# A change to a kernel

A Trainium2 kernel in raw Bass. Each change is traced through the code before it is run; then its result is given, and at the end why.

## The inputs

From the reference program:

~~~python
kernel_name = 'mk_gnn_resnorm_d4_gnn_r16_9fa0d0'
~~~

The reference program's inputs, by name, type and shape:

~~~text
x: float32 [6250, 64]
src: int32 [206250]
dst: int32 [206250]
edge_attr_64: float32 [206250, 64]
L0_gnn_W: float32 [64, 64]
L0_gnn_b: float32 [64]
L0_gnn_gamma: float32 [64]
L0_gnn_beta: float32 [64]
L1_gnn_Kv2v: float32 [4, 64, 64]
L1_gnn_Ke2v: float32 [4, 64, 64]
L1_gnn_Vv2v: float32 [4, 64, 64]
L1_gnn_Ve2v: float32 [4, 64, 64]
L1_gnn_Wu: float32 [4, 128, 128]
L1_gnn_bu: float32 [4, 128]
L1_gnn_ln_g: float32 [4, 128]
L1_gnn_ln_b: float32 [4, 128]
L1_gnn_Wm: float32 [4, 128, 64]
L1_gnn_bm: float32 [4, 64]
L1_gnn_mln_g: float32 [4, 64]
L1_gnn_mln_b: float32 [4, 64]
L1_gnn_Wc: float32 [256, 64]
L1_gnn_bc: float32 [64]
L1_gnn_bn_g: float32 [64]
L1_gnn_bn_b: float32 [64]
L2_gnn_W: float32 [64, 64]
L2_gnn_b: float32 [64]
L3_gnn_beta: float32 [1]
~~~

## The kernel

This version passes the check below. Parts that the changes do not touch are left out, as marked.

~~~python
from contextlib import ExitStack
import concourse.bass as bass
from concourse import mybir
F32 = mybir.dt.float32
BF16 = mybir.dt.bfloat16
I32 = mybir.dt.int32
ALU = mybir.AluOpType
ACT = mybir.ActivationFunctionType
AX = mybir.AxisListType.X
DVE = mybir.EngineType.DVE
PE = mybir.EngineType.PE
P = 128
N = 6250
E = 206250
D = 64
H = 4
G = 4
U = 4
T = -(-E // (P * U * G)) * U * G
NG = T // G
NBK = NG // U
NC = -(-N // P)
NP = NC * P
WIN = P
NW = NP + G * WIN
RUN = 256
RUNS = T * P // RUN
EDGES = NC + 1
PART = 10
NB = 7
BC = NC // NB
ROW1 = D + H * D
PAIR = D + 2 * H * D
SUM3 = D + 1
EPS = 1e-5
EPS1 = 128 * EPS
EPS_NORM = 1e-12
NBLK = -(-NP // 512)
TC = [min(P, T - i) for i in range(0, T, P)]
S = 8
R = T // S
SU = 4
KEY = 13
DUP = 256.0
DD = 7
CH_N = 392
GRP = 4 * CH_N
HALF = 2 * GRP
SLOTS = 4
NU = -(-NC // 2)
W_N = 448
WIDE = 2 * W_N
NQ = NP // WIDE
ASLOTS = 4
XB = 4
BIG = 1.0e30
ARENA = 26112
MAGIC = float(0x5F3759DF)
assert NBK % 2 == 1 and NC == NB * BC and EDGES % PART == 0
assert T == S * R and R % SU == 2 and NP == 2 * HALF and NP == NQ * WIDE and N + S <= NP and N < 1 << KEY
def steps(eng, body, n, first, last=0, u=U, spare=0):
    for g in range(first):
        body(g, g // u, g % u, False)
    with eng.Fori(first // u, (n - spare) // u) as k:
        for s in range(u):
            body(u * k + s, k, s, True)
    for g in range(n - spare, n + last):
        body(g, g // u, g % u, False)
def after(eng, semaphore, value):
    if not isinstance(value, int) or value > 0:
        eng.wait_ge(semaphore, value)
def gnn(nc, a, out):
    ctx = ExitStack()
    with ctx:
        def sb(name, shape, dt=F32):
            return ctx.enter_context(nc.sbuf_tensor(name, shape, dt))
        def sem(name):
            return ctx.enter_context(nc.semaphore(name))
        def dram(name, shape, dt=F32):
            return nc.dram_tensor(name, shape, dt, kind="Internal").ap()
# ... lines 81 to 88 left out
        acc = sb("acc", [P, 2, NW])
# ... lines 90 to 117 left out
        mg = sb("mg", [P, H * D])
# ... lines 119 to 143 left out
        def view(words, shape, parts=(0, P), dt=F32):
            at = arena[parts[0]:parts[1], top[0]:top[0] + words]
            top[0] += words
            at = at if dt == F32 else at.bitcast(dt)
            if len(shape) > 1:
                names = "abcde"[:len(shape)]
                at = at.rearrange(f"p ({' '.join(names)}) -> p {' '.join(names)}",
                                  **dict(zip(names, shape)))
            return at
# ... lines 153 to 189 left out
        both = arena[:, 0:NP]
# ... lines 191 to 194 left out
        nh_t = view(NP, [NP])
        shift_b = view(NP // 2, [NP // 2]).bitcast(BF16)
        nh_b = view(NU * P, [NU, P])
        far_w = [arena[:, top[0] + i * WIDE:top[0] + (i + 1) * WIDE].bitcast(BF16).rearrange(
            "p (a n) -> p a n", a=2) for i in range(2)]
        expo = [view(WIDE, [2, W_N]) for _ in range(XB)]
        den_e, den_o = view(WIDE, [WIDE]), view(WIDE, [WIDE])
        nh_two = arena[:, top[0] - 6 * WIDE:top[0] - 6 * WIDE + 2 * NC * D].rearrange("p (c a d) -> p c a d", a=2, d=D)
        top[0] = ARENA - ASLOTS * 2 * WIDE
        assert nh_two.shape[0] == P and 2 * NC * D <= ARENA - ASLOTS * 2 * WIDE - (NP + NP // 2 + NU * P)
        blk_a = [view(2 * WIDE, [2, WIDE]) for _ in range(ASLOTS)]
        top[0] = 2 * G * WIN
        pair = [view(G * PAIR, [G, PAIR]) for _ in range(U)]
# ... lines 208 to 212 left out
        o_sb = [view(G * H * D, [G * H, D]) for _ in range(2)]
# ... lines 214 to 223 left out
        psum = ctx.enter_context(nc.psum_tensor("psum", [P, 8, 512], F32))
# ... lines 225 to 257 left out
            def __init__(self, tag, slots):
                self.blk_in = [sem(f"blk_in{tag}_{i}") for i in range(slots)]
                self.used = sem(f"blk_used{tag}")
                self.sums = sem(f"half_sums{tag}")
                self.taken = sem(f"half_taken{tag}")
# ... lines 263 to 266 left out
        m_peak = sem("m_peak")
        x_in = [sem(f"adj_x_in{i}") for i in range(ASLOTS)]
        x_dots = sem("x_dots")
        x_exp = sem("x_exp")
        x_prob = sem("x_prob")
        x_used = sem("x_used")
        x_even = sem("x_den_even")
        x_odd = sem("x_den_odd")
        x_merged = sem("x_merged")
        x_sums = sem("x_sums")
        x_taken = sem("x_taken")
        idx_ready = sem("idx_ready1")
        dst_ready = sem("dst_ready1")
        kv_in = [sem(f"kv_in{s}") for s in range(U)]
# ... lines 281 to 292 left out
        chain1 = sem("chain1")
# ... lines 294 to 299 left out
        gm_ready = sem("gm_ready")
        o_done = sem("o_done")
        o_taken = sem("o_taken")
        chain2 = sem("chain2")
        sums1 = sem("sums1")
        added1 = sem("added1")
        y_affine = sem("y_affine")
        msg_ready = sem("msg_ready")
        CH = 15
        C2 = 1
        block = ctx.enter_context(nc.Block())
        loads = [
            (dst_t[:, :], a["dst_t"]),
            (base_b, a["dst_t"][0:1, :].to_broadcast([P, T])), (fm, a["x_t"]),
            (src_t[:, :], a["src_t"]),
            (xn, a["x"].rearrange("(p c) d -> p c d", c=NC)),
# ... lines 316 to 322 left out
        ALL_IN = 16 * len(loads)
# ... lines 324 to 334 left out
        def bases(engine, tiles):
            _, regs = nc.values_load_multi_w_load_instructions(
                tiles, engines=(engine,), min_val=0, max_val=N,
                skip_runtime_bounds_check_because="destinations are nodes")
            return regs
        def stream_heads(engine):
            return [bases(engine, dst_t[0:1, j * R:j * R + 1])[0] for j in range(1, S)]
        key_runs = key_lin.rearrange("(j r e) -> r j e", j=S, r=R)
        def strided(t):
            return t.rearrange("p (j r) -> p j r", j=S)
        def sides(u):
            return range(min(2, NC - 2 * u))
        def rows_of(side):
            return slice(side * D, (side + 1) * D)
        def span(q, i):
            return slice(q * WIDE + i * W_N, q * WIDE + (i + 1) * W_N)
        def halves_of(half, i):
            return slice(half * HALF + i * CH_N, half * HALF + (i + 1) * CH_N)
        def group_bases(engine, g):
            first = dst_t[0:1, bass.ds(g * G, U * G)].rearrange("p (u t) -> p u t", t=G)[:, :, 0]
            return bases(engine, first)
        def block_offsets(engine, g):
            _, regs = nc.values_load_multi_w_load_instructions(
                offs[0:1, bass.ds(g * G, U * G)], engines=(engine,), min_val=0, max_val=(G - 1) * WIN,
                skip_runtime_bounds_check_because="every node has an edge, so a tile begins at most a window on")
            return regs
        @block.vector
        def _(dve):
            V = nc.vector
            def link(ins, mark=None):
                vcount[0] += 1
                ins.then_inc(dve_step, 1)
                dve.wait_ge(dve_step, vcount[0])
                if mark:
                    marks[mark] = vcount[0]
            def act_done(name):
                dve.wait_ge(act_step, act_number[name])
            def wide(v):
                return v.unsqueeze(2).to_broadcast([P, NC, D])
            def rows_norm(dst, src, spare, name):
                total, mean = small[:, 0:NC], dn[:, :]
                link(V.tensor_reduce(total, src, AX, ALU.add))
                link(V.tensor_scalar(mean, total, 1.0 / D, None, ALU.mult))
                link(V.tensor_tensor(src, src, wide(mean), ALU.subtract))
                link(V.tensor_tensor(spare, src, src, ALU.mult))
                link(V.tensor_reduce(total, spare, AX, ALU.add))
                link(V.tensor_scalar(total, total, 1.0 / D, EPS, ALU.mult, ALU.add), mark=name)
                act_done(name)
                link(V.reciprocal(mean, total))
                link(V.tensor_tensor(dst, src, wide(mean), ALU.mult), mark=name + "_out")
            def bn_vectors(name, gamma, beta, src):
                sizes = [(i, min(512, N - i)) for i in range(0, N, 512)]
                for j, (i, n) in enumerate(sizes):
                    link(V.bn_stats(bn_out[0:D, j, :], src[:, i:i + n]))
                mean, var = small[0:D, 50:51], small[0:D, 51:52]
                scale, shift_ = small[0:D, 54:55], small[0:D, 56:57]
                link(V.bn_aggr(small[0:D, 50:52], bn_out[0:D, 0:len(sizes), :].rearrange("p a b -> p (a b)")))
                link(V.tensor_scalar(var, var, EPS, None, ALU.add), mark=name)
                act_done(name)
                link(V.reciprocal(small[0:D, 53:54], var))
                link(V.tensor_tensor(scale, small[0:D, 53:54], gamma, ALU.mult))
                link(V.tensor_tensor(small[0:D, 55:56], scale, mean, ALU.mult))
                link(V.tensor_tensor(shift_, beta, small[0:D, 55:56], ALU.subtract), mark=name + "_vec")
                return scale, shift_
            def evict(name, *ops):
                for b in range(NB):
                    dve.wait_ge(pe_batch, pe_number[name, b])
                    for op in ops:
                        link(op(slice(b * BC, (b + 1) * BC), node_ps[b % 2]), mark=f"{name}{b}")
            def spaced(ps, n):
                return ps[:, 0:BC * P].rearrange("p (c d) -> p c d", c=BC)[:, :, 0:n]
            def one_hot(dst, g):
                return V.tensor_tensor(
                    dst, rel[:, bass.ds(g * G, G)].unsqueeze(2).to_broadcast([P, G, WIN]),
                    iota_f[:, :].unsqueeze(1).to_broadcast([P, G, WIN]), ALU.is_equal)
# ... lines 410 to 423 left out
            def count(values, n, c, counts):
                vcount[0] += 1
                V.tensor_scalar(below[c % PART][:, 0:n], values, node_f[:, c:c + 1], 0.0, ALU.is_le, ALU.add,
                                accum_out=counts[:, c:c + 1]).then_inc(dve_step, 1)
# ... lines 428 to 494 left out
            def hot(g, k, s):
                after(dve, hot_kept[s % 2], 16 * (2 * k + s // 2))
                one_hot(hot_out[s % 2], g).then_inc(hot_made, 1)
# ... lines 498 to 526 left out
            def take_halves(d, to):
                for half in range(2):
                    for i in range(8):
                        dve.wait_ge(d.sums, 16 * half + 8 + i + 1)
                        link(V.tensor_copy(to[:, halves_of(half, i)], psum[:, i, 0:CH_N]))
                        dve.sem_inc(d.taken, 1)
            def add_heads(at_, mark):
                for j, head in enumerate(stream_heads(DVE)):
                    own = at_[:, bass.ds(head, 1)]
                    link(V.tensor_tensor(own, own, at_[:, N + 1 + j:N + 2 + j], ALU.add), mark=mark)
            take_halves(dense0, both)
            add_heads(both, "heads0")
            for half in range(2):
                dve.wait_ge(pe_batch, pe_number["fold0", half])
                own = acc[0:D, 0, half * HALF:(half + 1) * HALF].rearrange("p (i n) -> p i n", n=CH_N)
                link(V.tensor_tensor(own, own, psum[0:D, :, 0:CH_N], ALU.add), mark=f"fold0{half}")
# ... lines 543 to 563 left out
            Q = G * H
            def halves(p):
                return p.rearrange("p t (a n) -> p t a n", a=2)
            def product(k, s):
                z = s % 2
                dve.wait_ge(kv_in[s], 64 * (k + 1))
                dve.wait_ge(keys_in[s], 16 * (k + 1))
                dve.wait_ge(q_in[z], 64 * (2 * k + s // 2 + 1))
                V.tensor_tensor(halves(pair[s][:, :, D:PAIR]), halves(pair[s][:, :, D:PAIR]),
                                q[z].unsqueeze(2).to_broadcast([P, G, 2, H * D]), ALU.mult).then_inc(products, 1)
            held = []
            def sweep1(i, k, s, inside):
                now = [inside or 0 <= i - lag < NG for lag in range(5)]
                z, odd = s % 2, (s + 1) % 2
                if now[4] and s == 0:
                    held[:] = group_bases(DVE, i - 4)
                def stats(t):
                    for h in range(H):
                        V.bn_stats(st[:, t * H + h, :], halves(pair[s][:, :, D:PAIR])[:, t, :, h * D:(h + 1) * D]
                                   ).then_inc(stats1, 1)
                def gate_m(h):
                    dve.wait_ge(m_done, H * (i - 1) + h + 1)
                    dve.wait_ge(gated, H * (i - 1) + h + 1)
                    V.scalar_tensor_tensor(gm[odd][:, h, :, :].rearrange("p t n -> p (t n)"),
                                           psum[:, 4 + h % 2, :], cols[:, 0, h:h + 1],
                                           gate[:, h % 2, :], ALU.add, ALU.mult).then_inc(gm_ready, 1)
                def add():
                    dve.wait_ge(sums1, 2 * (i - 3))
                    after(dve, added1, i - 4)
                    own = acc[:, :, bass.ds(held[s], G * WIN)]
                    V.tensor_tensor(own, own, psum[:, 0:2, :], ALU.add).then_inc(added1, 1)
                if now[0]:
                    after(dve, chain1, i * CH)
                    dve.wait_ge(products, i + 1)
                    stats(0)
                    stats(1)
                if now[1]:
                    after(dve, o_done, 2 * (i - 2))
                    gate_m(0)
                if now[0]:
                    stats(2)
                    stats(3)
                if now[1]:
                    gate_m(1)
                if now[4]:
                    dve.wait_ge(y_affine, 2 * (i - 3))
                    after(dve, sums1, 2 * (i - 5))
                    V.scalar_tensor_tensor(msg[z], y[z], 0.01, y[z], ALU.mult, ALU.max).then_inc(msg_ready, 1)
                n = [0]
                def small_step(ins):
                    ins.then_inc(chain1, 1)
                    n[0] += 1
                def settle():
                    dve.wait_ge(chain1, i * CH + n[0])
                if now[0]:
                    dve.wait_ge(stats1, Q * (i + 1))
# ... lines 620 to 650 left out
                assert n[0] == CH
                if now[1]:
                    gate_m(2)
                if inside or i + 1 < NG:
                    product(k + (s + 1) // U, (s + 1) % U)
                if now[3]:
                    V.tensor_tensor(y[odd], o_sb[odd], root[:, Q:2 * Q].unsqueeze(2).to_broadcast([P, Q, D]),
                                    ALU.mult).then_inc(chain2, 1)
                if now[1]:
                    gate_m(3)
                if now[4]:
                    add()
            product(0, 0)
            steps(dve, sweep1, NG, 8, 4, spare=U)
            dve.wait_ge(added1, NG)
            act_done(f"fm{NBLK - 1}")
            dve.wait_ge(xn_in, 16)
            scale, shift_ = bn_vectors("bn1", vecs[:, 4:5], vecs[:, 5:6], fm)
            link(V.tensor_scalar(fm, fm, scale, shift_, ALU.mult, ALU.add))
            link(V.scalar_tensor_tensor(fm, fm, 0.01, fm, ALU.mult, ALU.max), mark="y1_f")
            evict("y1_n", lambda c, ps: V.tensor_tensor(xa[:, c, :], spaced(ps, D), xn[:, c, :], ALU.add))
            link(V.tensor_tensor(xa, xa, xn, ALU.add))
# ... lines 673 to 707 left out
            for n in range(NU * NQ):
# ... lines 709 to 713 left out
                V.tensor_tensor(own, own, psum[:, 4 * b:4 * b + 4, 0:W_N].rearrange("p (i a) n -> p a i n", a=2)[:, 0:z],
                                ALU.max).then_inc(m_peak, 1)
            dve.wait_ge(m_peak, NU * NQ)
            link(V.tensor_tensor(peak, peak, acc[:, 1, 0:NP], ALU.max))
            for j, head in enumerate(heads):
# ... lines 719 to 734 left out
            def prob(n):
                m, i = n // 2, n % 2
                z = len(sides(m % NU))
                if i == 0:
                    dve.wait_ge(x_in[m % ASLOTS], 16 * (m // ASLOTS + 1))
                dve.wait_ge(x_exp, n + 1)
                own = expo[n % XB][:, 0:z, :]
                V.scalar_tensor_tensor(own, own, BIG, blk_a[m % ASLOTS][:, 0:z, i * W_N:(i + 1) * W_N],
                                       ALU.min, ALU.mult).then_inc(x_prob, 1)
            def sum_odd(n):
                m, i = n // 2, n % 2
                u, w = m % NU, m // NU
                if 2 * u + 1 == NC:
                    dve.wait_ge(x_odd, n)
                    dve.sem_inc(x_odd, 1)
                else:
                    dve.wait_ge(x_prob, n + 1)
                    own, new = den_o[:, i * W_N:(i + 1) * W_N], expo[n % XB][:, 1, :]
                    if u == 0:
                        after(dve, x_merged, w)
                        V.tensor_copy(own, new).then_inc(x_odd, 1)
                    else:
                        dve.wait_ge(x_odd, n - 1)
                        V.tensor_tensor(own, own, new, ALU.add).then_inc(x_odd, 1)
                if u == NU - 1 and i == 1:
                    dve.wait_ge(x_odd, n + 1)
                    dve.wait_ge(x_even, n + 1)
                    V.tensor_tensor(acc[:, 1, w * WIDE:(w + 1) * WIDE], den_e, den_o, ALU.add).then_inc(x_merged, 1)
            last = 2 * NU * NQ
            for n in range(last):
                prob(n)
                if n >= 1:
                    sum_odd(n - 1)
            sum_odd(last - 1)
            dve.wait_ge(x_taken, NQ)
            dve.wait_ge(x_merged, NQ)
            add_heads(acc[:, 1, 0:NP], "den3")
            add_heads(acc[:, 0, 0:NP], "heads3")
            for b in range(NB):
                dve.wait_ge(pe_batch, pe_number["y3_n", b])
# ... lines 775 to 783 left out
        def _(act):
            A = nc.scalar
            def dve_done(mark):
                act.wait_ge(dve_step, marks[mark])
            def root(mark, v):
                dve_done(mark)
                A.activation(v, v, ACT.Sqrt).then_inc(act_step, 1)
            root("deg", dn[:, :])
            dve_done("dinv")
            A.dma_start(dinv_flat.rearrange("(p c) -> p c", c=NC), dn[:, :]).then_inc(dinv_out, 16)
            act.wait_ge(dinv_out, 16)
            A.dma_start(dinv_cols, dinv_flat.rearrange("(o n) -> o n", o=1).to_broadcast([D, NP])).then_inc(dinv_in, 16)
            dve_done("bm_parts")
            for i in range(3):
# ... lines 798 to 802 left out
            A.dma_start(key_lin[full:T * P].rearrange("(t e) -> t e", e=P), turned[0:TC[-1], T // P, :]).then_inc(lin_out, 16)
            act.wait_ge(lin_out, 32)
            for r in range(2):
                A.dma_start(key_rows[r], key_runs[r:r + 1].to_broadcast([P, S, P])).then_inc(rows_in[r], 16)
            def keys_out(g, k, s, inside):
                z = s % 2
                after(act, keys_kept[z], 16 * (2 * k + s // 2))
                for j in range(2):
                    act.wait_ge(keys0_done, 2 * g + j + 1)
                    A.activation(keys0[z][:, 2 * j * H * D:2 * (j + 1) * H * D], psum[:, 2 + 2 * z + j, :],
                                 ACT.Copy).then_inc(keys0_out, 1)
            steps(act, keys_out, NG, U)
            root("bn0", small[0:D, 51:52])
            dve_done("bn0_vec")
            A.activation(fm, fm, ACT.Relu, bias=small[0:D, 56:57], scale=small[0:D, 54:55]).then_inc(act_step, 1)
            root("ln0", small[:, 0:NC])
            dve_done("sweep1")
            def sweep1(i, k, s, inside):
                now = [inside or 0 <= i - lag < NG for lag in range(3)]
                z, odd = s % 2, (s + 1) % 2
                def norm(g, slot, z, h):
                    after(act, alpha_t, H * g + h - 1)
                    for t in range(G):
                        at_ = pair[slot][:, t, D:PAIR].rearrange("p (a n) -> p a n", a=2)[:, :, h * D:(h + 1) * D]
                        to = normal[h % 2][:, t, :].rearrange("p (a d) -> p a d", a=2)
                        n = t * H + h
                        A.activation(to, at_, ACT.Identity, bias=shift[z][:, n:n + 1],
                                     scale=rstd[z][:, n:n + 1]).then_inc(normed, 1)
                def sigmoid(h):
                    act.wait_ge(alpha_t, H * (i - 1) + h + 1)
                    after(act, gm_ready, H * (i - 1) + h - 1)
                    A.activation(gate[:, h % 2, :], psum[:, 2 + h % 2, :], ACT.Sigmoid,
                                 bias=cols[:, 2, h:h + 1], scale=cols[:, 1, h:h + 1]).then_inc(gated, 1)
                def take_o(j):
                    act.wait_ge(o_done, 2 * (i - 2) + j + 1)
                    pair = slice(2 * j * H, 2 * (j + 1) * H)
                    ps = psum[:, 6, :].rearrange("p (q d) -> p q d", d=D)
                    A.activation(o_sq[z][:, pair, 0:D], ps, ACT.Square, scale=(P / D) ** 0.5)
                    A.activation(o_sb[z][:, pair, :], ps, ACT.Copy).then_inc(o_taken, 1)
                if now[1]:
                    norm(i - 1, (s + 3) % U, odd, 1)
                    sigmoid(0)
                    norm(i - 1, (s + 3) % U, odd, 2)
                if now[0]:
                    act.wait_ge(xt_turned, i + 1)
                    after(act, m_done, H * (i - 3))
                    A.activation(xt[s][0:D].rearrange("p t n -> p (t n)"), psum[0:D, 7, :],
                                 ACT.Copy).then_inc(xt_ready, 1)
                if now[1]:
                    sigmoid(1)
                    norm(i - 1, (s + 3) % U, odd, 3)
                    sigmoid(2)
                if now[2]:
                    after(act, chain2, C2 * (i - 3))
                    take_o(0)
                if now[1]:
                    sigmoid(3)
                if now[0]:
                    act.wait_ge(chain1, CH * (i + 1))
                    norm(i, s, z, 0)
                if now[2]:
                    take_o(1)
            steps(act, sweep1, NG, 4, 2)
            for i in range(NBLK):
                act.wait_ge(pe_batch, pe_number["wc", i])
                n = min(512, NP - 512 * i)
                A.activation(fm[:, 512 * i:512 * i + n], psum[0:D, i % 4, 0:n], ACT.Identity,
                             bias=vecs[:, 3:4]).then_inc(act_step, 1)
            root("bn1", small[0:D, 51:52])
            root("ln1", small[:, 0:NC])
# ... lines 873 to 875 left out
            for n in range(NU * NQ):
                z = len(sides(n // NQ))
                act.wait_ge(m_in[n % ASLOTS], 16 * (n // ASLOTS + 1))
                after(act, m_dots, n - 1)
                A.activation(far_w[n % 2][:, 0:z, :], blk_a[n % ASLOTS][:, 0:z, :], ACT.Relu, bias=one_col[:, 0:1],
                             scale=-1.0).then_inc(m_far, 1)
            def take(w):
                act.wait_ge(x_sums, 4 * (w + 1))
                A.activation(acc[:, 0, w * WIDE:(w + 1) * WIDE].rearrange("p (i n) -> p i n", i=2), psum[:, 6:8, 0:W_N],
                             ACT.Copy).then_inc(x_taken, 1)
            act.wait_ge(shift_in, 32)
            for n in range(2 * NU * NQ):
                z, b = len(sides(n // 2 % NU)), n % 3
                act.wait_ge(x_dots, n + 1)
                after(act, x_used, n - XB + 1)
                after(act, x_even, n - XB + 1)
                after(act, x_odd, n - XB + 1)
                A.activation(expo[n % XB][:, 0:z, :], psum[:, 2 * b:2 * b + z, 0:W_N], ACT.Exp).then_inc(x_exp, 1)
                if n % (2 * NU) == 1 and n > 2 * NU:
                    take(n // (2 * NU) - 1)
            take(NQ - 1)
            root("ln3", small[:, 0:NC])
        @block.tensor
        def _(pe):
            M = nc.tensor
            def dve_done(mark):
                pe.wait_ge(dve_step, marks[mark])
            def node_pass(name, op):
                for b in range(NB):
                    if b >= 2:
                        dve_done(f"{name}{b - 2}")
                    for j in range(BC):
                        last = op(b * BC + j, node_ps[b % 2], j)
                    last.then_inc(pe_batch, 1)
            def to_nodes(src, n):
                return lambda c, ps, j: M.transpose(ps[:, j * P:j * P + n], src[0:n, c, :], ident[0:n, 0:n])
            def to_features(src):
                return lambda c, ps, j: M.transpose(ps[0:D, j * P:(j + 1) * P], src[:, c, :], ident[:, :])
            def times(w, n):
                return lambda c, ps, j: M.matmul(ps[:, j * n:(j + 1) * n], fm_c[:, c, :], w, start=True, stop=True)
# ... lines 916 to 933 left out
            def keys(g, k, s, inside):
                z = s % 2
                pe.wait_ge(edge0_in[z], 16 * (2 * k + s // 2 + 1))
                for j in range(2):
                    after(pe, keys0_out, 2 * (g - 2) + j + 1)
                    for t in range(2):
                        last = M.matmul(psum[:, 2 + 2 * z + j, t * H * D:(t + 1) * H * D],
                                        edge0[z][:, 2 * j + t, :], ke[D:P, :], start=True, stop=True)
                    last.then_inc(keys0_done, 1)
# ... lines 943 to 983 left out
            def sweep1(i, k, s, inside):
# ... lines 985 to 989 left out
                def turn_x():
                    pe.wait_ge(kv_in[s], 64 * (k + 1))
                    after(pe, xt_ready, i)
                    pe.sem_inc(turn_go, 1)
                    for t in range(G):
                        last = M.transpose(psum[0:D, 7, t * P:(t + 1) * P], pair[s][:, t, 0:D], ident[:, :])
                    last.then_inc(xt_turned, 1)
                def turn(h):
                    pe.wait_ge(normed, G * (H * (i - 1) + h + 1))
                    after(pe, gated, H * (i - 1) + h - 1)
                    for t in range(G):
                        last = M.transpose(psum[:, 2 + h % 2, t * P:(t + 1) * P],
                                           normal[h % 2][:, t, :], ident[:, :])
                    last.then_inc(alpha_t, 1)
                def m_u(h):
                    pe.wait_ge(xt_ready, i)
                    pe.wait_ge(ea_in[prev], 16 * ((i - 1) // U + 1) if isinstance(i, int) else 16 * (k + (s + 3) // U))
                    after(pe, gm_ready, H * (i - 1) + h - 1)
                    M.matmul(psum[:, 4 + h % 2, :], wvu[:, h, :], xt[prev].rearrange("p t n -> p (t n)"),
                             start=True, stop=True).then_inc(m_done, 1)
                def o_pair(j):
                    after(pe, o_taken, 2 * (i - 2) + j)
                    M.matmul(psum[:, 6, :], ones3[:, :], bm_parts[:, :], start=True, stop=False)
                    pe.wait_ge(gm_ready, H * (i - 1))
                    for t in range(2):
                        at_ = t * H * D
                        for h in range(H):
                            last = M.matmul(psum[:, 6, at_ + h * D:at_ + (h + 1) * D], gm[z][:, h, 2 * j + t, :],
                                            wm[:, h, :], start=False, stop=t * H + h == 2 * H - 1)
                    last.then_inc(o_done, 1)
                def clear_sums():
                    after(pe, added1, i - 4)
                    for half in range(2):
                        M.matmul(psum[:, half, :], zero_row[0:1, :], zero_row[0:1, 0:1].to_broadcast([1, G * WIN]),
                                 start=True, stop=False)
                def sums(j):
                    pe.wait_ge(hot_in[z], 16 * (2 * (k - 1) + s // 2 + 1))
                    pe.wait_ge(msg_ready, i - 3)
                    for t in (2 * j, 2 * j + 1):
                        for half in range(2):
                            last = M.matmul(psum[:, half, bass.ds(held[G * s + t], WIN)],
                                            msg[z][:, t * H + 2 * half:t * H + 2 * half + 2, :].rearrange("p h d -> p (h d)"),
                                            onehot[z][:, t, :], start=False, stop=t == G - 1)
                    last.then_inc(sums1, 1)
                if now[0]:
                    turn_x()
# ... lines 1036 to 1052 left out
                if now[2]:
                    o_pair(1)
                if now[4]:
                    sums(1)
            held = []
            steps(pe, sweep1, NG, 8, 4)
            pe.wait_ge(added1, NG)
            for i in range(NBLK):
                n = min(512, NP - 512 * i)
                if i >= 4:
                    pe.wait_ge(act_step, act_number[f"fm{i - 4}"])
                for j in range(2):
                    last = M.matmul(psum[0:D, i % 4, 0:n], wc[:, j, :], acc[:, j, 512 * i:512 * i + n],
                                    start=j == 0, stop=j == 1)
# ... lines 1067 to 1076 left out
            def folded(c, ps, j):
                return M.matmul(ps[:, j * P:j * P + D], acc_c[:, c, :], fold[:, :], start=True, stop=True)
            def folded_den(c, ps, j):
                folded(c, ps, j)
                return M.matmul(ps[:, j * P + D:j * P + SUM3], den_c[:, c, :], one_col[:, :], start=True, stop=True)
# ... lines 1082 to 1086 left out
            def dots(u, at_, bank, alone):
                for side in sides(u):
                    last = M.matmul(psum[:, bank + side, 0:W_N], nh_b[rows_of(side), u, :], nh_t[rows_of(side), at_],
                                    start=True, stop=alone)
                return last
# ... lines 1092 to 1112 left out
            def scores(n):
                m, i, b = n // 2, n % 2, n % 3
                u, w = m % NU, m // NU
                after(pe, x_exp, n - 2)
                dots(u, span(w, i), 2 * b, False)
                for side in sides(u):
                    last = M.matmul(psum[:, 2 * b + side, 0:W_N], ones_b[rows_of(side), :], shift_b[rows_of(side), span(w, i)],
                                    start=False, stop=True)
                last.then_inc(x_dots, 1)
# ... lines 1122 to 1149 left out
        def _(pool):
            K = nc.gpsimd
# ... lines 1152 to 1163 left out
            def gather(dst, table, idx, landed):
                pool.sem_inc(gather_go, 1)
                for t in range(G):
                    K.indirect_dma_start(out=dst[:, t, :], out_offset=None, in_=table,
                                         in_offset=bass.IndirectOffsetOnAxis(ap=idx[:, t:t + 1], axis=0)
                                         ).then_inc(landed, 16)
            def next_block(blk, r, landed, copied):
                for s in range(U):
                    after(pool, landed[s], 64 * (blk - 1))
                K.tensor_copy(idx_blk[r][:, :], src_t[:, bass.ds(blk * U * G, U * G)]).then_inc(copied, 1)
            def blocks(body, landed, copied, first=1):
                def pair_of(kk, inside):
                    for r in range(2):
                        blk = 2 * kk + r
                        pool.wait_ge(copied, blk + 1)
                        for s in range(U):
                            if s == U // 2 and (inside or blk + 1 < NBK):
                                next_block(blk + 1, (r + 1) % 2, landed, copied)
                            body(blk * U + s, s, idx_blk[r][:, s * G:(s + 1) * G])
                        if not inside and blk + 1 == NBK:
                            break
                next_block(0, 0, landed, copied)
                for kk in range(first):
                    pair_of(kk, False)
                with pool.Fori(first, NBK // 2) as kk:
                    pair_of(kk, True)
                pair_of(NBK // 2, False)
            def put(r, k, s, inside):
                pool.wait_ge(cells_ready, r + 1)
                for j in range(S):
                    q = j // (S // 2)
                    if j % (S // 2) == 0:
                        after(pool, put_done[q], 16 * (S // 2) * r)
                        pool.sem_inc(put_go, 1)
                    K.indirect_dma_start(out=adj, out_offset=bass.IndirectOffsetOnAxis(ap=put_idx[s][:, j:j + 1], axis=0),
                                         in_=put_val[s][:, j:j + 1], in_offset=None, compute_op=ALU.add
                                         ).then_inc(put_done[q], 16)
                pool.sem_inc(reused, 1)
            pool.wait_ge(filled, 16 * 2 * NC)
            steps(pool, put, R, SU, u=SU, spare=2)
            pool.wait_ge(dve_step, marks["sweep1"])
            def affine(g, z):
                y4 = y[z].rearrange("p (t h) d -> p t (h d)", t=G)
                pool.wait_ge(chain2, C2 * (g + 1))
                K.tensor_tensor(y4, y4, mg[:, :].unsqueeze(1).to_broadcast([P, G, H * D]),
                                ALU.mult).then_inc(y_affine, 1)
                pool.wait_ge(y_affine, 2 * g + 1)
                K.tensor_tensor(y4, y4, mb[:, :].unsqueeze(1).to_broadcast([P, G, H * D]),
                                ALU.add).then_inc(y_affine, 1)
            Q = G * H
            def sweep1(g, s, idx):
                z = s % 2
                after(pool, q_in[z], 64 * (g // 2) if isinstance(g, int) else (g - z) * 32)
                K.tensor_copy(idx_dst[z][:, :], dst_t[:, bass.ds(g * G, G)]).then_inc(dst_ready, 1)
                after(pool, normed, Q * (g - 3))
                after(pool, xt_turned, g - 3)
                gather(pair[s][:, :, 0:ROW1], table1, idx, kv_in[s])
                pool.wait_ge(dst_ready, g + 1)
                after(pool, products, g - 1)
                gather(q[z], table1q, idx_dst[z], q_in[z])
                if not isinstance(g, int) or g >= 5:
                    affine(g - 5, 1 - z)
            blocks(sweep1, kv_in, idx_ready, 2)
            for g in range(NG, NG + 5):
                affine(g - 5, (g - 5) % 2)
            for n in range(2 * NU * NQ):
                m, i = n // 2, n % 2
                u, w = m % NU, m // NU
                pool.wait_ge(x_prob, n + 1)
                own, new = den_e[:, i * W_N:(i + 1) * W_N], expo[n % XB][:, 0, :]
                if u == 0:
                    after(pool, x_merged, w)
                    K.tensor_copy(own, new).then_inc(x_even, 1)
                else:
                    pool.wait_ge(x_even, n - 1)
                    K.tensor_tensor(own, own, new, ALU.add).then_inc(x_even, 1)
        @block.sync
        def _(sp):
            def dve_done(mark):
                sp.wait_ge(dve_step, marks[mark])
            for dst, src in loads:
                sp.dma_start(dst, src).then_inc(s_load, 16)
# ... lines 1246 to 1250 left out
            for c in range(NC):
                for half in range(2):
                    sp.dma_start(adj_rows[:, c, half * HALF:(half + 1) * HALF], zeros).then_inc(filled, 16)
            dve_done("deg")
            def whole_group(kept, g):
                if isinstance(g, int):
                    return kept[g, :, :]
                return kept[bass.ds(g, 1), :, :].rearrange("o p n -> (o p) n")
            def keep(g, k, s, inside):
                z = s % 2
                after(sp, keys0_done, 2 * (g - 1))
                sp.dma_start(edge0[z].rearrange("p t n -> p (t n)"), a["edge_t"][:, bass.ds(g * G * P, G * P)]
                             ).then_inc(edge0_in[z], 16)
                if inside or g >= 1:
                    send(g - 1, 1 - z)
            def send(g, z):
                sp.wait_ge(hot_made, g + 1)
                sp.dma_start(whole_group(kept_hot, g), hot_out[z].rearrange("p t w -> p (t w)")
                             ).then_inc(hot_kept[z], 16)
                sp.wait_ge(keys0_out, 2 * (g + 1))
                sp.dma_start(whole_group(kept_keys, g), keys0[z]).then_inc(keys_kept[z], 16)
            def key_tiles(r, k, s, inside):
                if inside or r >= 2:
                    sp.wait_ge(dedup, DD * (r - 2) + 1)
                    sp.dma_start(key_rows[s % 2], key_runs[bass.ds(r, 1)].to_broadcast([P, S, P])
                                 ).then_inc(rows_in[s % 2], 16)
                keep(2 * r, 2 * k + s // 2, 2 * (s % 2), inside)
                keep(2 * r + 1, 2 * k + s // 2, 2 * (s % 2) + 1, True)
            steps(sp, key_tiles, R, SU, u=SU, spare=2)
            send(NG - 1, 1)
            def pair_rows(u, at_):
                return adj_rows[:, 2 * u:2 * u + len(sides(u)), at_]
            def blocks_in(d):
                for half in range(2):
                    for u in range(NU):
                        for piece in range(2):
                            n = (half * NU + u) * 2 + piece
                            after(sp, d.used, n - SLOTS + 1)
                            at_ = half * HALF + piece * GRP
                            sp.dma_start(blk[n % SLOTS][:, 0:len(sides(u)), :], pair_rows(u, slice(at_, at_ + GRP))
                                         ).then_inc(d.blk_in[n % SLOTS], 16)
            for z in range(2):
                sp.wait_ge(hot_kept[z], 16 * (NG // 2))
                sp.wait_ge(keys_kept[z], 16 * (NG // 2))
            sp.wait_ge(dedup, DD * R)
            for q in range(2):
# ... lines 1297 to 1306 left out
            Q = G * H
            def edges(g, k, s, inside):
                if inside or g >= 6:
                    z = s % 2
# ... lines 1311 to 1313 left out
                if inside or g < NG:
                    after(sp, normed, Q * (g - 3))
                    sp.dma_start(pair[s][:, :, ROW1:PAIR], whole_group(kept_keys, g).rearrange("p (t n) -> p t n", t=G)
                                 ).then_inc(keys_in[s], 16)
                    after(sp, m_done, H * (g - 3))
                    sp.dma_start(xt[s][D:P].rearrange("p t n -> p (t n)"),
                                 a["edge_t"][:, bass.ds(g * G * P, G * P)]).then_inc(ea_in[s], 16)
            steps(sp, edges, NG, 8, 6)
            sp.wait_ge(added1, NG)
            sp.dma_start(xn, table1.rearrange("(p c) d -> p c d", c=NC)[:, :, 0:D]).then_inc(xn_in, 16)
            dve_done("y1_f")
            blocks_in(dense2)
            def block_a(u, q, slot, landed):
                sp.dma_start(blk_a[slot][:, 0:len(sides(u)), :], pair_rows(u, slice(q * WIDE, (q + 1) * WIDE))
                             ).then_inc(landed[slot], 16)
            sp.wait_ge(dense2.used, 4 * NU)
            for n in range(NU * NQ):
                after(sp, m_far, n - ASLOTS + 1)
                block_a(n // NQ, n % NQ, n % ASLOTS, m_in)
            sp.wait_ge(m_far, NU * NQ)
            for m in range(ASLOTS):
                block_a(m % NU, m // NU, m, x_in)
# ... lines 1336 to 1341 left out
            for m in range(ASLOTS, NU * NQ):
                sp.wait_ge(x_prob, 2 * (m - ASLOTS + 1))
                block_a(m % NU, m // NU, m % ASLOTS, x_in)
            dve_done("ln3_out")
# ... lines 1346 to 1350 left out
def kernel(**inputs):
# ... lines 1352 to 1356 left out
    def get(name):
        return np.asarray(inputs[name])
    def c(v):
        return np.ascontiguousarray(v)
# ... lines 1361 to 1383 left out
    aps = {n: nc.dram_tensor("in_" + n, v.shape, mybir.dt.from_np(v.dtype), kind="ExternalInput").ap()
           for n, v in arrays.items()}
    out = nc.dram_tensor("out", (N, D), F32, kind="ExternalOutput").ap()
# ... lines 1387 to 1390 left out
~~~

## The check

Each version is built for the chip and then run in the instruction-level simulator with its race detector on. The run must end, and the outputs must be finite and agree with the reference within bounds. A version can fail by a data race, a semaphore race, a deadlock, NaN or inf, wrong values, a read of memory that it has not written, or a refusal by the build. The simulator fills memory that was never written with NaN and refuses most reads of bytes that still belong to an earlier tile.

## Change 1, to the kernel above

~~~diff
--- before.py
+++ after.py
@@ -9,6 +9,7 @@
 AX = mybir.AxisListType.X
 DVE = mybir.EngineType.DVE
 PE = mybir.EngineType.PE
+ACTE = mybir.EngineType.Activation
 P = 128
 N = 6250
 E = 206250
@@ -198,7 +199,7 @@
         far_w = [arena[:, top[0] + i * WIDE:top[0] + (i + 1) * WIDE].bitcast(BF16).rearrange(
             "p (a n) -> p a n", a=2) for i in range(2)]
         expo = [view(WIDE, [2, W_N]) for _ in range(XB)]
-        den_e, den_o = view(WIDE, [WIDE]), view(WIDE, [WIDE])
+        den = view(2 * WIDE, [2, WIDE])
         nh_two = arena[:, top[0] - 6 * WIDE:top[0] - 6 * WIDE + 2 * NC * D].rearrange("p (c a d) -> p c a d", a=2, d=D)
         top[0] = ARENA - ASLOTS * 2 * WIDE
         assert nh_two.shape[0] == P and 2 * NC * D <= ARENA - ASLOTS * 2 * WIDE - (NP + NP // 2 + NU * P)
@@ -270,8 +271,7 @@
         x_exp = sem("x_exp")
         x_prob = sem("x_prob")
         x_used = sem("x_used")
-        x_even = sem("x_den_even")
-        x_odd = sem("x_den_odd")
+        x_den = sem("x_den")
         x_merged = sem("x_merged")
         x_sums = sem("x_sums")
         x_taken = sem("x_taken")
@@ -306,7 +306,7 @@
         y_affine = sem("y_affine")
         msg_ready = sem("msg_ready")
         CH = 15
-        C2 = 1
+        C2 = G * H
         block = ctx.enter_context(nc.Block())
         loads = [
             (dst_t[:, :], a["dst_t"]),
@@ -571,12 +571,9 @@
                 dve.wait_ge(q_in[z], 64 * (2 * k + s // 2 + 1))
                 V.tensor_tensor(halves(pair[s][:, :, D:PAIR]), halves(pair[s][:, :, D:PAIR]),
                                 q[z].unsqueeze(2).to_broadcast([P, G, 2, H * D]), ALU.mult).then_inc(products, 1)
-            held = []
             def sweep1(i, k, s, inside):
                 now = [inside or 0 <= i - lag < NG for lag in range(5)]
                 z, odd = s % 2, (s + 1) % 2
-                if now[4] and s == 0:
-                    held[:] = group_bases(DVE, i - 4)
                 def stats(t):
                     for h in range(H):
                         V.bn_stats(st[:, t * H + h, :], halves(pair[s][:, :, D:PAIR])[:, t, :, h * D:(h + 1) * D]
@@ -587,11 +584,6 @@
                     V.scalar_tensor_tensor(gm[odd][:, h, :, :].rearrange("p t n -> p (t n)"),
                                            psum[:, 4 + h % 2, :], cols[:, 0, h:h + 1],
                                            gate[:, h % 2, :], ALU.add, ALU.mult).then_inc(gm_ready, 1)
-                def add():
-                    dve.wait_ge(sums1, 2 * (i - 3))
-                    after(dve, added1, i - 4)
-                    own = acc[:, :, bass.ds(held[s], G * WIN)]
-                    V.tensor_tensor(own, own, psum[:, 0:2, :], ALU.add).then_inc(added1, 1)
                 if now[0]:
                     after(dve, chain1, i * CH)
                     dve.wait_ge(products, i + 1)
@@ -606,7 +598,7 @@
                 if now[1]:
                     gate_m(1)
                 if now[4]:
-                    dve.wait_ge(y_affine, 2 * (i - 3))
+                    dve.wait_ge(y_affine, i - 3)
                     after(dve, sums1, 2 * (i - 5))
                     V.scalar_tensor_tensor(msg[z], y[z], 0.01, y[z], ALU.mult, ALU.max).then_inc(msg_ready, 1)
                 n = [0]
@@ -654,15 +646,15 @@
                 if inside or i + 1 < NG:
                     product(k + (s + 1) // U, (s + 1) % U)
                 if now[3]:
-                    V.tensor_tensor(y[odd], o_sb[odd], root[:, Q:2 * Q].unsqueeze(2).to_broadcast([P, Q, D]),
-                                    ALU.mult).then_inc(chain2, 1)
+                    for n in range(Q):
+                        h = n % H
+                        V.scalar_tensor_tensor(y[odd][:, n, :], o_sb[odd][:, n, :], root[:, Q + n:Q + n + 1],
+                                               mg[:, h * D:(h + 1) * D], ALU.mult, ALU.mult).then_inc(chain2, 1)
                 if now[1]:
                     gate_m(3)
-                if now[4]:
-                    add()
             product(0, 0)
             steps(dve, sweep1, NG, 8, 4, spare=U)
-            dve.wait_ge(added1, NG)
+            dve.wait_ge(added1, 3 * NG)
             act_done(f"fm{NBLK - 1}")
             dve.wait_ge(xn_in, 16)
             scale, shift_ = bn_vectors("bn1", vecs[:, 4:5], vecs[:, 5:6], fm)
@@ -741,31 +733,28 @@
                 own = expo[n % XB][:, 0:z, :]
                 V.scalar_tensor_tensor(own, own, BIG, blk_a[m % ASLOTS][:, 0:z, i * W_N:(i + 1) * W_N],
                                        ALU.min, ALU.mult).then_inc(x_prob, 1)
-            def sum_odd(n):
+            def add_weights(n):
                 m, i = n // 2, n % 2
                 u, w = m % NU, m // NU
-                if 2 * u + 1 == NC:
-                    dve.wait_ge(x_odd, n)
-                    dve.sem_inc(x_odd, 1)
+                z = len(sides(u))
+                dve.wait_ge(x_prob, n + 1)
+                own, new = den[:, 0:z, i * W_N:(i + 1) * W_N], expo[n % XB][:, 0:z, :]
+                if u == 0:
+                    after(dve, x_merged, w)
+                    V.tensor_copy(own, new).then_inc(x_den, 1)
                 else:
-                    dve.wait_ge(x_prob, n + 1)
-                    own, new = den_o[:, i * W_N:(i + 1) * W_N], expo[n % XB][:, 1, :]
-                    if u == 0:
-                        after(dve, x_merged, w)
-                        V.tensor_copy(own, new).then_inc(x_odd, 1)
-                    else:
-                        dve.wait_ge(x_odd, n - 1)
-                        V.tensor_tensor(own, own, new, ALU.add).then_inc(x_odd, 1)
+                    dve.wait_ge(x_den, n - 1)
+                    V.tensor_tensor(own, own, new, ALU.add).then_inc(x_den, 1)
                 if u == NU - 1 and i == 1:
-                    dve.wait_ge(x_odd, n + 1)
-                    dve.wait_ge(x_even, n + 1)
-                    V.tensor_tensor(acc[:, 1, w * WIDE:(w + 1) * WIDE], den_e, den_o, ALU.add).then_inc(x_merged, 1)
+                    dve.wait_ge(x_den, n + 1)
+                    V.tensor_tensor(acc[:, 1, w * WIDE:(w + 1) * WIDE], den[:, 0, :], den[:, 1, :], ALU.add
+                                    ).then_inc(x_merged, 1)
             last = 2 * NU * NQ
             for n in range(last):
                 prob(n)
                 if n >= 1:
-                    sum_odd(n - 1)
-            sum_odd(last - 1)
+                    add_weights(n - 1)
+            add_weights(last - 1)
             dve.wait_ge(x_taken, NQ)
             dve.wait_ge(x_merged, NQ)
             add_heads(acc[:, 1, 0:NP], "den3")
@@ -818,8 +807,10 @@
             root("ln0", small[:, 0:NC])
             dve_done("sweep1")
             def sweep1(i, k, s, inside):
-                now = [inside or 0 <= i - lag < NG for lag in range(3)]
+                now = [inside or 0 <= i - lag < NG for lag in range(5)]
                 z, odd = s % 2, (s + 1) % 2
+                if now[4] and s == 0:
+                    held[:] = group_bases(ACTE, i - 4)
                 def norm(g, slot, z, h):
                     after(act, alpha_t, H * g + h - 1)
                     for t in range(G):
@@ -862,7 +853,16 @@
                     norm(i, s, z, 0)
                 if now[2]:
                     take_o(1)
-            steps(act, sweep1, NG, 4, 2)
+                if now[4]:
+                    act.wait_ge(sums1, 2 * (i - 3))
+                    after(act, added1, 3 * (i - 4))
+                    for half in range(2):
+                        own = acc[:, half, bass.ds(held[s], 1)]
+                        A.activation(own, psum[:, half, 0:1], ACT.Identity, bias=own).then_inc(added1, 1)
+                    A.activation(acc[:, :, 1:NW][:, :, bass.ds(held[s], G * WIN - 1)], psum[:, 0:2, 1:G * WIN],
+                                 ACT.Copy).then_inc(added1, 1)
+            held = []
+            steps(act, sweep1, NG, 8, 4)
             for i in range(NBLK):
                 act.wait_ge(pe_batch, pe_number["wc", i])
                 n = min(512, NP - 512 * i)
@@ -888,8 +888,7 @@
                 z, b = len(sides(n // 2 % NU)), n % 3
                 act.wait_ge(x_dots, n + 1)
                 after(act, x_used, n - XB + 1)
-                after(act, x_even, n - XB + 1)
-                after(act, x_odd, n - XB + 1)
+                after(act, x_den, n - XB + 1)
                 A.activation(expo[n % XB][:, 0:z, :], psum[:, 2 * b:2 * b + z, 0:W_N], ACT.Exp).then_inc(x_exp, 1)
                 if n % (2 * NU) == 1 and n > 2 * NU:
                     take(n // (2 * NU) - 1)
@@ -1018,7 +1017,7 @@
                                             wm[:, h, :], start=False, stop=t * H + h == 2 * H - 1)
                     last.then_inc(o_done, 1)
                 def clear_sums():
-                    after(pe, added1, i - 4)
+                    after(pe, added1, 3 * (i - 4))
                     for half in range(2):
                         M.matmul(psum[:, half, :], zero_row[0:1, :], zero_row[0:1, 0:1].to_broadcast([1, G * WIN]),
                                  start=True, stop=False)
@@ -1056,7 +1055,7 @@
                     sums(1)
             held = []
             steps(pe, sweep1, NG, 8, 4)
-            pe.wait_ge(added1, NG)
+            pe.wait_ge(added1, 3 * NG)
             for i in range(NBLK):
                 n = min(512, NP - 512 * i)
                 if i >= 4:
@@ -1205,9 +1204,6 @@
             def affine(g, z):
                 y4 = y[z].rearrange("p (t h) d -> p t (h d)", t=G)
                 pool.wait_ge(chain2, C2 * (g + 1))
-                K.tensor_tensor(y4, y4, mg[:, :].unsqueeze(1).to_broadcast([P, G, H * D]),
-                                ALU.mult).then_inc(y_affine, 1)
-                pool.wait_ge(y_affine, 2 * g + 1)
                 K.tensor_tensor(y4, y4, mb[:, :].unsqueeze(1).to_broadcast([P, G, H * D]),
                                 ALU.add).then_inc(y_affine, 1)
             Q = G * H
@@ -1226,17 +1222,6 @@
             blocks(sweep1, kv_in, idx_ready, 2)
             for g in range(NG, NG + 5):
                 affine(g - 5, (g - 5) % 2)
-            for n in range(2 * NU * NQ):
-                m, i = n // 2, n % 2
-                u, w = m % NU, m // NU
-                pool.wait_ge(x_prob, n + 1)
-                own, new = den_e[:, i * W_N:(i + 1) * W_N], expo[n % XB][:, 0, :]
-                if u == 0:
-                    after(pool, x_merged, w)
-                    K.tensor_copy(own, new).then_inc(x_even, 1)
-                else:
-                    pool.wait_ge(x_even, n - 1)
-                    K.tensor_tensor(own, own, new, ALU.add).then_inc(x_even, 1)
         @block.sync
         def _(sp):
             def dve_done(mark):
@@ -1319,7 +1304,8 @@
                     sp.dma_start(xt[s][D:P].rearrange("p t n -> p (t n)"),
                                  a["edge_t"][:, bass.ds(g * G * P, G * P)]).then_inc(ea_in[s], 16)
             steps(sp, edges, NG, 8, 6)
-            sp.wait_ge(added1, NG)
+            sp.wait_ge(added1, 3 * NG)
+            sp.wait_ge(chain1, CH * (NG + 4))
             sp.dma_start(xn, table1.rearrange("(p c) d -> p c d", c=NC)[:, :, 0:D]).then_inc(xn_in, 16)
             dve_done("y1_f")
             blocks_in(dense2)
~~~

### Trace

1. Hunks in order.
- `ACTE`: a new engine constant.
- `den`: one `[2, WIDE]` view replaces `den_e, den_o`.
- Semaphores: `x_den` replaces `x_even` and `x_odd`. `C2` goes from 1 to G*H = 16.
- DVE `sweep1`: `held`, `add()` and its waits leave. The `y_affine` wait becomes `i - 3`. `y` is now built by 16 `scalar_tensor_tensor` steps with `root` columns and `mg`. The final wait is `3 * NG`.
- DVE `add_weights`: sums both sides into `den`, then merges.
- ACT `sweep1`: lags 0..4, `group_bases(ACTE, ...)`, three activations into `acc` from PSUM banks 0 and 1, and `steps(…, 8, 4)`. The exp wait moves to `x_den`.
- PE: `added1` waits are scaled by 3.
- Pool: the multiply in `affine` and the whole even-sum loop leave.
- SP: waits `3 * NG` and `CH * (NG + 4)` before loading `xn`.

2. Constants. T = 101*16 = 1616, NG = 404, R = 202, NP = 49*128 = 6272, NW = 6784. The largest base is N = 6250. `acc[:, :, 1:NW]` has 6783 columns, and 6250 + 511 = 6761 fits.

3. Does the new add lose sums? The old code added all 512 columns. The new one adds column `held[s]` only (`bias=own`) and then copies columns base+1..base+511 over `acc`. That is right only if no earlier group put anything nonzero past this group's base. `block_offsets` takes tile offsets 0..(G-1)*WIN from the group base, and its comment "a tile begins at most a window on" fits destinations that rise through the tiles. Then group g-1's largest destination is at most group g's base. Its columns past that hold zeros, because `clear_sums` zeroes both whole banks through `zero_row`, and the shared column is added. Padding is 206848 - 206250 = 598 edges, at the top end if it carries N, which `max_val=N` allows. The last group then begins at 6250 and writes only from there. Two groups with an equal base add in the shared column and copy columns that were zero. The algebra holds.

4. ACT registers. At i = 4, s = 0, `group_bases(ACTE, 0)` loads groups 0..3; i = 4..7 use `held[0..3]`. At i = 4k+s in the loop, `held` was loaded at 4k with i-4 = 4(k-1), so `held[s]` is group i-4. The tail i = 404..407 reloads at 404 from group 400. `Fori(2, 101)` covers 8..403. `held = []` stands in the ACT function before `steps`, so the closure finds it.

5. `added1` counts. Group i-4 waits `3 * (i - 4)`, which is all three increments of groups 0..i-5. At i = 4 the value is 0 and is skipped; at i = 8 it is 12, groups 0..3. PE's `clear_sums` uses the same number before clearing banks 0 and 1. The final 1212 = 3*404. The printed increments all come from ACT, a strict FIFO. Inside one group the three writes are disjoint: half 0 base, half 1 base, and base+1 onward. The `bias=own` read of bytes an earlier group copied is covered by the semaphore wait.

6. PSUM. ACT reads banks 0 and 1 after `sums1 >= 2 * (i - 3)`, which counts both `sums` calls of group i-4. PE refills only after `added1`. DVE no longer reads those banks in the sweep, so no collision is left there. The Trainium skill gives an activation scale and bias as immediates or per-partition pointers, with PSUM input and SBUF output allowed. `[P,1]` fp32 bias fits. The skill does not say whether that pointer may be held in a register; that is the least certain operand.

7. Does ACT's new blocking wait close a cycle? ACT at the end of trip i waits on PE's `sums(1)` of trip i. That needs `o_pair(1)`, which waits `o_taken` 2*(i-2)+1, given by `take_o(0)` earlier in ACT's trip i. `take_o(1)` also precedes the add, and its `o_done` comes before `sums(1)`. `msg_ready` i-3 comes from DVE mid-trip i, after `gate_m(1)`, whose `gated` came from `sigmoid(1)`, already issued. DVE also needs `y_affine` i-3, from Pool's trip i+1. Pool there waits `normed` Q*(i-2), `products` i and `chain2` 16*(i-3), all produced by trip i-1. The printed lines give no cycle.

8. DVE `y` steps. `y[odd]` belongs to group i-3; its previous tenant i-5 was read by `msg` in trip i-1, after `y_affine` i-4. The 16 steps write disjoint rows; row n = t*H + h takes `mg[:, h*D:(h+1)*D]`, matching the old `(t h) d` view. The value is o*root*mg, and Pool adds `mb`. `chain2` reaches 16(g+1) and Pool waits `C2 * (g + 1)`. ACT's `o_sb` reuse waits 16*(i-3), groups through i-4. Both counts agree.

9. Does `for n in range(Q)` break the counter list `n = [0]`? `small_step` and `settle` close over `n`, but `assert n[0] == CH` comes before the loop, and only `gate_m(3)` follows. The next call rebinds `n = [0]`. Harmless. The steps writing `root` are in lines left out (sweep1); the old `y` step read the same columns at the same place.

10. `mg` is now read by DVE. Its writer is in lines left out. In the printed lines Pool read it after the DVE mark `sweep1`, so DVE, which issues that mark, likely already had that order.

11. Waits that left with `add()`. `msg[z]` keeps its own `sums1` 2*(i-5), covering group i-6. `acc` zeroing reaches ACT through `dve_done("sweep1")` and again through `msg_ready` then `sums1`. SP once inferred from `added1` that DVE was past its last chain. Now it waits `chain1` 15*408 = 6120. The assert holds on each of the 408 trips i = 0..407, so that value is met exactly.

12. Normalising phase. For n, `add_weights` waits `x_den >= n - 1`, meaning 0..n-2 are done, the previous writer of the same i. For u = 0 it waits `x_merged` w, which follows the merge's read. For u = 24 z = 1, so only `den[:, 0]` grows, and side 1 keeps its sum through u = 23. The merge waits n + 1. ACT's exp n waits `x_den` n-3, so entry n-4 has left `expo[n % 4]`; it also waits `x_used`. `prob(n)` follows `add_weights(n-2)`, so exp n is never starved. `den` is 2*WIDE words, as before, and both merge inputs start at partition 0.

13. Former tenants of the `den` bytes: Pool wrote the even half after `x_prob`, a DVE increment, and DVE's own wait for `x_prob` n + 1 in `add_weights` gives it at least that ordering. Nothing printed uses `den_e`, `x_even` or `x_odd` any more; the weigh lines are partly left out.

14. Weighing: no fault emerges. The riskiest new access is the copy over `acc` columns base+1..base+511, closed by sorted destinations, cleared banks and `after(act, added1, 3 * (i - 4))`. What remains is the register-addressed bias and the lines left out. The forecast is that the version passes.

Verdict before the run: it passes the check (chance of passing: 86 in 100).

### Result

The version passed the check. It also gave the right result on a Trainium2 chip.

## Why change 1 passed

A near version failed with a data race:

~~~text
PsumBankConflict: PSUM bank conflict (core 0): DVE READ(psum) and the earlier Activation READ(psum) both use PSUM bank 0, partitions 0-31, and nothing orders them: the earlier instruction is Activation instruction #926 and engine DVE is only synchronized with Activation instructions through #919.
Prior Instruction I-6552 : ACT Activation out=[dt.float32@acc_set:R[Activation_tmp_6550][[13568, 128], [6784, 2], [1, 511]]] in=[dt.float32@psum_set+1:[[4096, 128], [512, 2], [1, 511]], 0, 1, 0] func=ActivationFunctionType.Copy  update:S[added1]++1
[cut]
~~~

From that version to this one (the hunks that bear on the fault; 4 others are left out):

~~~diff
--- before.py
+++ after.py
@@ -589,10 +585,4 @@
                                            psum[:, 4 + h % 2, :], cols[:, 0, h:h + 1],
                                            gate[:, h % 2, :], ALU.add, ALU.mult).then_inc(gm_ready, 1)
-                def carry():
-                    dve.wait_ge(sums1, 2 * (i - 3))
-                    after(dve, added1, i - 4)
-                    after(dve, carried, i - 4)
-                    own = acc[:, :, bass.ds(held[s], 1)]
-                    V.tensor_tensor(own, own, psum[:, 0:2, 0:1], ALU.add).then_inc(carried, 1)
                 if now[0]:
                     after(dve, chain1, i * CH)
@@ -663,10 +653,7 @@
                 if now[1]:
                     gate_m(3)
-                if now[4]:
-                    carry()
             product(0, 0)
             steps(dve, sweep1, NG, 8, 4, spare=U)
-            dve.wait_ge(added1, NG)
-            dve.wait_ge(carried, NG)
+            dve.wait_ge(added1, 3 * NG)
             act_done(f"fm{NBLK - 1}")
             dve.wait_ge(xn_in, 16)
@@ -869,5 +856,8 @@
                 if now[4]:
                     act.wait_ge(sums1, 2 * (i - 3))
-                    after(act, added1, i - 4)
+                    after(act, added1, 3 * (i - 4))
+                    for half in range(2):
+                        own = acc[:, half, bass.ds(held[s], 1)]
+                        A.activation(own, psum[:, half, 0:1], ACT.Identity, bias=own).then_inc(added1, 1)
                     A.activation(acc[:, :, 1:NW][:, :, bass.ds(held[s], G * WIN - 1)], psum[:, 0:2, 1:G * WIN],
                                  ACT.Copy).then_inc(added1, 1)
@@ -1028,6 +1018,5 @@
                     last.then_inc(o_done, 1)
                 def clear_sums():
-                    after(pe, added1, i - 4)
-                    after(pe, carried, i - 4)
+                    after(pe, added1, 3 * (i - 4))
                     for half in range(2):
                         M.matmul(psum[:, half, :], zero_row[0:1, :], zero_row[0:1, 0:1].to_broadcast([1, G * WIN]),
~~~

The easiest place to break was the drain of PSUM banks 0 and 1, split into a first column that is added and 511 columns that are copied. In the near version both engines passed `sums1` at `2 * (i - 3)`. DVE's `carry()` then read `psum[:, 0:2, 0:1]` while Activation copied `psum[:, 0:2, 1:G * WIN]`. DVE's `after(dve, added1, i - 4)` covered only the copies of groups 0 to i-5, not the copy of group i-4. The message shows exactly that copy: `[512, 2], [1, 511]`, `update:S[added1]++1`, Activation #926, with DVE synchronized only through #919. Columns were disjoint, but the bank was shared.

The message gives the rule that unordered reads by two engines in one bank and partition group conflict. The PSUM page agrees: it counts ScalarE and VectorE reads against each other as a collision.

Here `A.activation(own, psum[:, half, 0:1], ACT.Identity, bias=own)` moves the first column to Activation, so all three reads sit on one strict FIFO queue. `after(act, added1, 3 * (i - 4))` orders them behind earlier groups, and `after(pe, added1, 3 * (i - 4))` holds the next clearing until all three have finished. Copying over `acc` is sound because destinations rise and the cleared banks leave zeros beyond the group's own nodes (code, partly through the comment in `block_offsets`).

The trace in hindsight. The forecast was right. Steps 5 and 6 decided it: three `added1` increments per group, 1212 in all, and no DVE read of banks 0 and 1 in the printed sweep. Step 6 stated the absence of a collision briefly but correctly. Its doubt about a bias pointer at a register offset is settled: the build accepted it, and the chip gave the right result. Step 3 rested on sorted destinations and on padding at N, step 10 on the left-out writer of `mg`, and step 11 on left-out zeroing of `acc`. Step 13 discussed the old Pool sum, which this version removes; the earlier users of those arena bytes lie partly in left-out lines.

To carry over. When the evacuation of a PSUM bank is divided between two engines, check that a wait orders their accesses by bank and partition group, even if both only read and their columns are disjoint. When one engine takes all the pieces, recount every wait on the semaphore that they increment.
